# A change to a kernel

A Trainium2 kernel in raw Bass. Each change is traced through the code before it is run; then its result is given, and at the end why.

## The inputs

From the reference program:

~~~python
kernel_name = 'mk_audio_tower_d2_tok_audfeat256_r4_0ecc2e'
~~~

The reference program's inputs, by name, type and shape:

~~~text
x: float32 [8, 4, 750]
L0_tok_conv_w: float32 [9, 4, 4, 3]
L0_tok_conv_b: float32 [9, 4]
L0_tok_bn_gamma: float32 [9, 4]
L0_tok_bn_beta: float32 [9, 4]
L0_tok_bn_mean: float32 [9, 4]
L0_tok_bn_var: float32 [9, 4]
L0_tok_out_w: float32 [64, 4, 1]
L0_tok_out_b: float32 [64]
L0_attn_Q: float32 [8, 32, 64]
L0_attn_K: float32 [8, 32, 64]
L0_attn_VO: float32 [8, 64, 64]
L0_ffn_gate_w: float32 [64, 8]
L0_ffn_gate_b: float32 [8]
L0_ffn_w1: float32 [8, 64, 256]
L0_ffn_b1: float32 [8, 256]
L0_ffn_w2: float32 [8, 256, 64]
L0_ffn_b2: float32 [8, 64]
L1_attn_pos_phases: float32 [4096, 32]
L1_attn_window_deltas: float32 [5]
L1_attn_mc_w: float32 [64, 64]
L1_attn_mc_b: float32 [64]
L1_attn_hop_w1: float32 [96, 64]
L1_attn_hop_b1: float32 [64]
L1_attn_hop_w2: float32 [64, 132]
L1_attn_hop_b2: float32 [132]
L1_attn_cpe_w: float32 [64, 32]
L1_attn_cpe_b: float32 [32]
L1_attn_ve_w: float32 [64, 64]
L1_attn_ve_b: float32 [64]
L1_attn_kce_w: float32 [64, 64]
L1_attn_kce_b: float32 [64]
L1_attn_ksk_w1: float32 [128, 64]
L1_attn_ksk_b1: float32 [64]
L1_attn_ksk_w2: float32 [64, 32]
L1_attn_ksk_b2: float32 [32]
L1_attn_sg_w1: float32 [64, 32]
L1_attn_sg_b1: float32 [32]
L1_attn_sg_w2: float32 [32, 1]
L1_attn_sg_b2: float32 [1]
L1_attn_ln_g: float32 [64]
L1_attn_ln_b: float32 [64]
L1_attn_out_w: float32 [64, 64]
L1_attn_out_b: float32 [64]
L1_ffn_router_w1: float32 [64, 32]
L1_ffn_router_b1: float32 [32]
L1_ffn_router_w2: float32 [32, 6]
L1_ffn_router_b2: float32 [6]
L1_ffn_expert_w1: float32 [6, 64, 64]
L1_ffn_expert_b1: float32 [6, 64]
L1_ffn_expert_w2: float32 [6, 64, 64]
L1_ffn_expert_b2: float32 [6, 64]
L1_ffn_expert_w3: float32 [6, 64, 64]
L1_ffn_expert_b3: float32 [6, 64]
~~~

## The kernel

This version passes the check below. Parts that the changes do not touch are left out, as marked.

~~~python
from contextlib import ExitStack
import concourse.bass as bass
import numpy as np
from concourse import mybir
F32 = mybir.dt.float32
BF16 = mybir.dt.bfloat16
U32 = mybir.dt.uint32
ALU = mybir.AluOpType
ACT = mybir.ActivationFunctionType
AX = mybir.AxisListType.X
B, CIN, L, D = 8, 4, 750, 64
NP, NJ, R = 4, 6, 125
NT, NG = NP * NJ, NP * NJ * 2
HALF = L // 2
# ... lines 15 to 23 left out
PH, PP, WN = 4, 32, 5
# ... lines 25 to 33 left out
GB, CVB, KSB, TCB, WGB, OB, RB2, WD, OBX = (
    0, 8, 264, 392, 648, 658, 722, 728, 733)
NBIAS = 861
def build(nc, t, out):
    with ExitStack() as ctx:
        ctx.enter_context(nc.allow_non_contiguous_dma(reason="small weights are laid out on their way in"))
        def sb(name, shape, dt=F32):
            return ctx.enter_context(nc.sbuf_tensor(name, shape, dt))[tuple(slice(None) for _ in shape)]
        psum = ctx.enter_context(nc.psum_tensor("psum", [128, 8, 512], F32))
        bank = [psum[:, i, :] for i in range(8)]
        xbuf = nc.dram_tensor("expert_in", [E0 * ROWS, D], F32, kind="Internal").ap()
        ybuf = nc.dram_tensor("expert_out", [E0 * ROWS, D], F32, kind="Internal").ap()
        H = sb("H", [R, NP, NJ, 2, D])
        XN = sb("XN", [R, NP, NJ, 2, D])
        XT = sb("XT", [128, NP * L])
# ... lines 49 to 54 stand in the diff
        zero1 = sb("zero1", [128, 1])
        lnst = sb("lnst", [R, 4, NP, 2 * NJ])
        bias = sb("bias", [128, NBIAS])
        iota8 = sb("iota8", [R, 8])
        trig = sb("trig", [R, 2, NJ * PP + WN])
        halfpi = sb("halfpi", [128, 1])
        big = sb("big", [128, 2])
        WCOLS = [("gw", 16), ("hop1", 128), ("hop2", 264), ("wta", 320), ("ksk1", 128), ("ksm", 128), ("sg1", 64), ("ksk2", 64), ("sg2", 2), ("outw", 128),
                 ("rw1", 64), ("rw2", 12), ("b1", 16), ("b2", 4), ("e1b", 3), ("e2b", 6), ("kb", 1), ("sgb1", 1),
                 ("hopb", 1), ("rb1", 1), ("lng", 1), ("lnb", 1)]
        wall = sb("wall", [128, sum(n for _, n in WCOLS)])
        W, at = {}, 0
# ... lines 67 to 69 left out
        qkp = sb("qkp", [128, 2, 2, HEADS * QR])
        vox = sb("vox", [128, 4, 130])
        slot_in = sb("slot_in", [R, NG], U32)
        slot_out = sb("slot_out", [R, NG], U32)
        prob = sb("prob", [R, NG])
        pk = sb("pk", [R, NG])
        ASIZE = 37660
        arena = sb("arena", [128, ASIZE])
# ... lines 78 to 116 left out
        PPF = sb("PPF", [128, L])
# ... lines 118 to 150 left out
        HG, at = view(0, [2 * L])
        KG, at = view(at, [2 * L])
        SG, at = view(at, [2 * L])
        CX, at = view(at, [2 * L])
        CV1 = at + NJ * 256
        CV, at = view(at, [3 * NJ, 2, 2, D], parts=R)
        TC1 = at + 2 * NJ * 128
        CS0 = at
        TC, at = view(at, [6 * NJ, PH, PP], parts=R)
        TK1 = at + NJ * 128
        TK, at = view(at, [3 * NJ, 2, 2, PP], parts=R)
# ... lines 162 to 169 left out
        QQ = TC.rearrange("r g h p -> r g (h p)")
        FF = SC.rearrange("r g h p -> r g (h p)")
        QF, at = view(at, [8, 2 * R])
        PT, at = view(at, [4, 4, PH, PP], parts=R)
# ... lines 174 to 183 left out
        WG, at = view(at, [NJ, 10], parts=R)
# ... lines 185 to 208 left out
        S = {}
        def sem(*names):
            for n in names:
                S[n] = ctx.enter_context(nc.semaphore(n))
        sem(*[f"bank_full{i}" for i in range(8)], *[f"bank_free{i}" for i in range(8)])
        sem(*[f"{what}{k}" for k in range(4) for what in ("centred", "squared", "variance", "normed")])
        sem("dve_chain", "act_chain", "pool_chain", "rstd0")
        sem("zeroed", "dma_conv", "dma_weights", "consts", "w96", "conv_w", "bn_var", "bn_rstd",
            "conv_x", "vo_ready", "xbuf_zero",
            "ppt", "ppf", "trig_r", "trig_done")
# ... lines 219 to 227 stand in the diff
        full = [S[f"bank_full{i}"] for i in range(8)]
        free = [S[f"bank_free{i}"] for i in range(8)]
        jobs = {}
        def take(pe, name):
            k = len(jobs)
            jobs[name] = k
# ... lines 234 to 236 left out
        def filled(eng, name):
            k = jobs[name]
            eng.wait_ge(full[k % 8], k // 8 + 1)
            return bank[k % 8], free[k % 8]
        def emptied(eng, name):
            k = jobs[name]
            eng.wait_ge(free[k % 8], k // 8 + 1)
# ... lines 244 to 249 left out
        def phases_of(p, heads, keys):
            return (heads[:, held2(p)].rearrange("r g h p -> r (g h p)"),
                    keys[:, held(p)].rearrange("r j k a p -> r (j k a p)"))
        def over(ap, n, width):
            return ap.unsqueeze(2).to_broadcast([ap.shape[0], n, width])
# ... lines 255 to 266 left out
        mx, im, pos, sums, kept, sl, sx, tx, sy = (r1[:, i, :] for i in range(9))
# ... lines 268 to 273 left out
        events = [("places", 0), ("gathered", 0), ("centre", 1, 0), ("variance", 1, 0), ("transpose", 1, 0), ("mean", 0),
                  ("hidden", 0), ("gathered", 1), ("centre", 1, 1), ("variance", 1, 1), ("tokens", 0, 0), ("tokens", 0, 1),
                  ("transpose", 1, 1), ("widths", 0), ("sines", 0), ("mean", 1), ("weights", 0),
                  ("cosines", 0), ("chunk", 0)]
        for x in range(NT + 16):
# ... lines 279 to 287 left out
            if p + 1 < NP:
                events += [[("hidden", p + 1)], [("tokens", p + 1, 0)], [("tokens", p + 1, 1)],
                           [("widths", p + 1), ("sines", p + 1)], [("weights", p + 1), ("cosines", p + 1)],
# ... lines 291 to 377 left out
        before = [("proj", 0, 0, qk, th, a) for th in range(2) for qk in range(2) for a in range(2)]
# ... lines 379 to 381 left out
        after = [("out", b, j, h) for j in range(4, NJ) for h in range(2)]
# ... lines 383 to 453 left out
        def _(pe):
# ... lines 455 to 531 left out
            def ring(job):
# ... lines 533 to 586 left out
                elif kind == "pos":
                    b = job[1]
                    pe.wait_ge(S["onehot"], b + 1)
# ... lines 590 to 682 left out
            pe.wait_ge(S["w_late"], 16 * 3)
            def expert_in(e):
                emptied(pe, ("xbt", e, 0))
                emptied(pe, ("xbt", e, 1))
# ... lines 687 to 694 left out
            def expert_out(e):
                for a in range(2):
                    for fh in range(2):
                        for nn in range(2):
                            emptied(pe, ("h1", e, a, fh, nn))
# ... lines 700 to 707 left out
            def expert_back(e):
                emptied(pe, ("y", e, 0))
                emptied(pe, ("y", e, 1))
# ... lines 711 to 724 left out
            def hidden(p):
                for h in range(2):
                    emptied(pe, ("xt", 1, p, h))
                for th in range(2):
                    cols = slice(p * L + th * HALF, p * L + (th + 1) * HALF)
                    own = slice(p % 2 * L + th * HALF, p % 2 * L + (th + 1) * HALF)
                    for name, w in (("hop", W["hop1"]), ("sg", W["sg1"])):
                        ps, done = take(pe, (name, p, th))
                        pe.matmul(ps[0:w.shape[1], 0:HALF], w, XT[:, cols], start=True, stop=True).then_inc(done, 1)
                    if th == 0:
                        pe.wait_ge(S["cx"], p + 1)
                    ps, done = take(pe, ("ksk", p, th))
                    pe.matmul(ps[:, 0:HALF], W["ksk1"], XT[:, cols], start=True, stop=False)
                    pe.matmul(ps[:, 0:HALF], W["ksm"], CX[:, own], start=False, stop=True).then_inc(done, 1)
            def tokens(p, h):
                if h == 0:
# ... lines 741 to 756 stand in the diff
                    ps, done = take(pe, (name, p))
                    pe.matmul(ps[0:R, 0:2 * NJ], m[0:R, 0:R], GA[:, 0, 2 * NJ * p:2 * NJ * (p + 1)],
                              start=True, stop=True).then_inc(done, 1)
            def features(x):
                p, j = divmod(x, NJ)
                g = 2 * NJ * (p % 3) + 2 * j
# ... lines 763 to 768 left out
            def masked(x):
                p, j = divmod(x, NJ)
                g = 2 * NJ * (p % 3) + 2 * j
                for k in range(2):
                    ps, done = take(pe, ("sm", x, k))
                    for a in range(2):
                        if k == 0:
                            emptied(pe, ("qf", x, a))
# ... lines 777 to 779 left out
                if j < NJ - 1:
                    ps, done = take(pe, ("state", x))
                    for a in range(2):
                        for c in range(2):
                            last = pe.matmul(ps[64 * c:64 * c + 64, a * D:(a + 1) * D], FF[:, g + a, 64 * c:64 * c + 64],
                                             CV[:, g // 2, a, c, :], start=True, stop=True, tile_position=(0, 64 * c))
                    last.then_inc(done, 1)
            def retrieved(x):
                p, j = divmod(x, NJ)
                g = 2 * NJ * (p % 3) + 2 * j
                emptied(pe, ("sm", x, 0))
                emptied(pe, ("sm", x, 1))
# ... lines 792 to 794 left out
                for a in range(2):
                    o = ps[0:R, a * D:(a + 1) * D]
                    pe.matmul(o, SM[:, x % 4, 0, a, :], CV[:, g // 2, a, 0, :], start=True, stop=False)
                    last = pe.matmul(o, SM[:, x % 4, 1, a, :], CV[:, g // 2, a, 1, :], start=False, stop=(j == 0))
# ... lines 799 to 802 left out
            def product(p):
                pe.wait_ge(S["out_scaled"], 1)
                for h in range(2):
                    emptied(pe, ("xt", 2, p, h))
                for h in range(2):
                    ps, done = take(pe, ("product", p, h))
                    for n in range(3):
                        c = p * L + (3 * h + n) * R
                        last = pe.matmul(ps[0:R, n * 128:(n + 1) * 128], XT[:, c:c + R], W["outw"],
                                         start=True, stop=True)
                    last.then_inc(done, 1)
            def router(p):
                if p == 0:
                    pe.wait_ge(S["w_late"], 16 * 11)
                for th in range(2):
                    emptied(pe, ("xt", 3, p, th))
                for th in range(2):
                    cols = slice(p * L + th * HALF, p * L + (th + 1) * HALF)
                    ps, done = take(pe, ("rh", p, th))
                    pe.matmul(ps[0:64, 0:HALF], W["rw1"], XT[:, cols], start=True, stop=True).then_inc(done, 1)
            def logit(p):
                for th in range(2):
                    emptied(pe, ("rh", p, th))
# ... lines 826 to 842 left out
            def bias3():
                pe.wait_ge(S["b2_laid"], 1)
# ... lines 845 to 849 left out
            def layer1(k):
                p, th, ep = steps1[k]
                cols = slice(p * L + th * HALF, p * L + (th + 1) * HALF)
# ... lines 853 to 949 left out
        def _(sp):
# ... lines 951 to 982 left out
            sp.dma_start(w1p[0:64], t["L0_ffn_w1"][0:4].rearrange("e d f -> d e f")).then_inc(S["w_late"], 16)
            sp.dma_start(w1p[64:128], t["L0_ffn_w1"][4:8].rearrange("e d f -> d e f")).then_inc(S["w_late"], 16)
            sp.dma_start(w2e.rearrange("f e h d -> f (e h) d"),
                         t["L0_ffn_w2"].rearrange("e (h f) d -> f (e h) d", h=2)).then_inc(S["w_late"], 16)
            sp.wait_ge(S["scattered"], 16 * NG)
# ... lines 988 to 991 left out
            for e in range(4):
                emptied(sp, ("yb", e, 0))
                emptied(sp, ("yb", e, 1))
                sp.dma_start(ybuf[2 * e * ROWS:2 * (e + 1) * ROWS].rearrange("(r c) d -> r (c d)", r=128),
                             XB[:, e].rearrange("r c x -> r (c x)")).then_inc(S["y_stored"], 16)
            sp.wait_ge(S["late_zero"], 1)
            for a in range(2):
                r = slice(64 * a, 64 * a + 64)
                w2 = t["L1_ffn_expert_w2"].rearrange("(ep e) d h -> e d ep h", e=2)
                sp.dma_start(e1w[r].rearrange("d ep (e h) -> d (ep e) h", e=2),
                             t["L1_ffn_expert_w1"].rearrange("e d h -> d e h")).then_inc(S["w_late"], 16)
                sp.dma_start(e2w[r], w2[a]).then_inc(S["w_late"], 16)
                sp.dma_start(e3w[r].rearrange("d ep e h -> d (ep e) h"),
                             t["L1_ffn_expert_w3"].rearrange("e d h -> d e h")).then_inc(S["w_late"], 16)
                sp.dma_start(b3r[70 * a:70 * a + E1], t["L1_ffn_expert_b3"]).then_inc(S["w_late"], 16)
            for n in range(2 * NP):
                p, th = divmod(n, 2)
                emptied(sp, ("yt", n))
# ... lines 1010 to 1014 left out
        def _(pool):
            n_ = [0]
            def link(ins):
                n_[0] += 1
                ins.then_inc(S["pool_chain"], 1)
                pool.wait_ge(S["pool_chain"], n_[0])
# ... lines 1021 to 1039 left out
                               pattern=[[-1, 128]], channel_multiplier=1).then_inc(S["consts"], 1)
            pool.affine_select(out=triu[:, :], in_=triu[:, :], compare_op=ALU.is_ge, fill=0.0, base=0,
                               pattern=[[1, 128]], channel_multiplier=-1)
            pool.memset(zero1[:, :], 0.0)
            pool.memset(wearly, 0.0)
            pool.memset(qload, 0.0)
            pool.memset(wall[:, :], 0.0)
# ... lines 1047 to 1052 stand in the diff
                      allow_small_or_imprecise_dtypes=True).then_inc(S["consts"], 1)
            pool.wait_ge(S["bn_var"], 1)
            pool.tensor_tensor(bn[:, 1, :], bn[:, 0, :], mhalf[0:96, 0:NB], ALU.pow).then_inc(S["bn_rstd"], 1)
            pool.wait_ge(S["vo_ready"], 1)
            for h2 in range(2):
                v = vox[:, :, 65 * h2 + 64:65 * h2 + 65]
                ins = pool.affine_select(out=v, in_=v, compare_op=ALU.not_equal, fill=1.0, base=-(63 + 64 * h2),
# ... lines 1060 to 1077 left out
            for job in order:
# ... lines 1079 to 1120 left out
                elif kind == "choose":
                    b = job[1]
                    pool.wait_ge(S["onehot"], b + 1)
# ... lines 1124 to 1132 left out
                elif kind == "slots":
# ... lines 1134 to 1146 left out
                elif kind == "scatter":
# ... lines 1148 to 1150 left out
                    pool.indirect_dma_start(out=xbuf, out_offset=bass.IndirectOffsetOnAxis(ap=slot_in[:, g:g + 1],
                                                                                           axis=0),
                                            in_=XN[:, p, j, a, :], in_offset=None, bounds_check=E0 * ROWS - 1,
                                            oob_is_err=False).then_inc(S["scattered"], 16)
            pool.memset(big[:, 0:1], 1.0e4).then_inc(S["big"], 1)
            pool.memset(big[:, 1:2], -1.0e4).then_inc(S["big"], 1)
# ... lines 1157 to 1164 left out
            pool.iota(out=pos1, pattern=[[1, L]], base=1, channel_multiplier=0,
                      allow_small_or_imprecise_dtypes=True).then_inc(S["pos"], 1)
# ... lines 1167 to 1173 left out
            for event in events:
                kind, x = event[0:2]
                if kind == "weights":
                    g = slice(2 * NJ * x, 2 * NJ * (x + 1))
                    pool.wait_ge(S["gc"], x + 1)
                    link(pool.tensor_tensor(GA[:, 5, g], GA[:, 4, g], mhalf[0:R, 0:2 * NJ], ALU.pow))
                    pool.tensor_scalar(GA[:, 5, g], GA[:, 5, g], RS, None, ALU.mult).then_inc(S["rg"], 1)
# ... lines 1181 to 1184 left out
                elif kind == "room":
                    k = jobs[("ao", NT - 1)]
                    pool.wait_ge(full[k % 8], k // 8 + 1)
                    pool.memset(b3r, 0.0).then_inc(S["late_zero"], 1)
# ... lines 1189 to 1202 left out
                    pool.tensor_scalar(W["e2b"], W["e2b"], -1.0, None, ALU.mult).then_inc(S["b2_laid"], 1)
        @block.scalar
        def _(act):
            for i in range(NB):
# ... lines 1207 to 1209 left out
                act.activation(xr, ps[0:96, 0:SEG], ACT.Relu, bias=W96[:, PAR + i:PAR + i + 1]).then_inc(done, 1)
                if i == 4:
                    for qk in range(2):
                        for a in range(2):
                            ps, done = filled(act, ("qkp", qk, a))
                            act.wait_ge(S["zeroed"], 1)
                            act.activation(qkp[:, a, qk, :], ps[:, 0:256], ACT.Copy).then_inc(done, 1)
                if i == 5:
                    ps, done = filled(act, "kcet")
                    act.activation(W["kcet"][0:64, 0:64], ps[0:64, 0:64], ACT.Copy)
                    act.activation(W["kcet"][0:64, 64:128], ps[0:64, 0:64], ACT.Copy).then_inc(done, 1)
                    ps2, done2 = filled(act, "kb")
                    act.activation(W["kb"], ps2[:, 0:1], ACT.Identity, bias=W["kb1"]).then_inc(done2, 1)
# ... lines 1223 to 1236 left out
            for n, (half, s) in enumerate(halves):
                if n % 2:
                    ps, done = filled(act, ("h0", half, s))
                    act.activation(H[:, :, 2 * s + half].rearrange("r p a d -> r a p d"),
                                   ps[0:R, :].rearrange("r (a p d) -> r a p d", a=2, p=NP), ACT.Copy).then_inc(done, 1)
# ... lines 1242 to 1258 left out
            act.activation(trig[:, 0, :], trig[:, 0, :], ACT.Sin, bias=halfpi[0:R, :], scale=-1.0)\
               .then_inc(S["trig_done"], 1)
            to_xt(0, 0)
            def projected(job):
# ... lines 1263 to 1265 left out
                act.activation((QH if qk == 0 else KH)[:, p + NP * a, g, th * HALF:(th + 1) * HALF],
                               ring_bank[k % RB][:, 0:HALF], ACT.Copy,
# ... lines 1268 to 1275 left out
            def ctx_out(m):
# ... lines 1277 to 1280 left out
                act.activation(CT[:, b % 2, hp, th * THIRD:(th + 1) * THIRD], ctx_bank[:, 0:THIRD], ACT.Copy)\
                   .then_inc(S["ctx_out"], 1)
            def copied(job):
# ... lines 1284 to 1288 left out
                act.activation(OC[:, n % 2, 4 * h:4 * h + 4, :], ring_bank[k % RB][0:R, 0:4 * (D + 1)]
                               .rearrange("r (h c) -> r h c", c=D + 1), ACT.Copy).then_inc(ring_free[k % RB], 1)
            def weigh(b):
                act.wait_ge(S["route_ld"], b + 1)
                act.activation(LD, LD, ACT.Exp).then_inc(S["route_ex"], 1)
# ... lines 1294 to 1309 left out
            def copy_out(name, dst):
                ps, done = filled(act, name)
                k = jobs[name]
                act.activation(dst, ps[0:dst.shape[0], 0:dst.shape[1]], ACT.Copy).then_inc(done, 1)
            for e in range(4):
                copy_out(("xbt", e, 0), XBT[:, e, 0:CH])
            for kind, e in ffn_order:
                if kind == "h1":
                    for fh in range(2):
                        for nn in range(2):
                            ps, done = filled(act, ("h1", e, 0, fh, nn))
                            act.activation(HM[:, e % 2, 0, fh, nn * CH:(nn + 1) * CH], ps[:, 0:CH], ACT.Relu,
                                           bias=W["b1"][:, 2 * e + fh:2 * e + fh + 1]).then_inc(done, 1)
                elif kind == "y":
                    for nn in range(2):
                        ps, done = filled(act, ("y", e, nn))
                        act.activation(YT[:, e, nn * CH:(nn + 1) * CH], ps[:, 0:CH], ACT.Identity,
                                       bias=W["b2"][:, e:e + 1]).then_inc(done, 1)
                else:
                    copy_out(("yb", e, 0), XB[0:RW, e, 0:4, :].rearrange("r c d -> r (c d)"))
            def hidden(p):
                for th in range(2):
                    own = slice(p % 2 * L + th * HALF, p % 2 * L + (th + 1) * HALF)
                    emptied(act, ("hop", p, th))
                    act.activation(HG[:, own], HG[:, own], ACT.Gelu).then_inc(S["hop_act"], 1)
# ... lines 1335 to 1345 stand in the diff
                act.activation(GA[:, 0, g].rearrange("r (n c) -> r n c", c=2), WG[:, :, 8:10], ACT.Tanh, scale=0.5)\
                   .then_inc(S["gate_tanh"], 1)
            def window(p):
# ... lines 1349 to 1355 stand in the diff
                act.wait_ge(S["sines"], 2 * (p + 1))
                for i, x in enumerate(phases_of(p, TC, TK)):
                    act.activation(x, x, ACT.Abs).then_inc(S["absd"], 1)
                for i, x in enumerate(phases_of(p, TC, TK)):
                    act.wait_ge(S["absd"], 2 * p + i + 1)
                    act.activation(x, x, ACT.Sin, bias=halfpi[0:R, :], scale=-PI).then_inc(S["cosines"], 1)
            def memory_features(q):
# ... lines 1363 to 1365 left out
                act.wait_ge(S["rg"], p + 1)
                act.wait_ge(S["gate"], p + 1)
                for n in range(4):
                    v = CV[:, tiles.start + n // 2, n % 2, 1, :]
                    act.activation(v, v, ACT.Copy, scale=GA[:, 0, 4 * q + n:4 * q + n + 1])
                act.wait_ge(S["prod"], q + 1)
                for n in range(4):
                    key = 4 * (tiles.start + n // 2) + n % 2
                    act.activation(QQ[:, g.start + n, 64:128].rearrange("r (i p) -> r i p", i=2), KS[:, :, key, :],
                                   ACT.Copy, scale=GA[:, 5, 4 * q + n:4 * q + n + 1])
                for i, x in ((0, TK), (1, SK)):
                    act.activation(FF[:, g, 64 + 32 * i:96 + 32 * i].rearrange("r (j a) p -> r j a p", a=2),
                                   x[:, tiles, 1], ACT.Copy)
                    last = act.activation(FF[:, g, 32 * i:32 * i + 32].rearrange("r (j a) p -> r j a p", a=2),
                                          trig[:, i, 2 * c * PP:(2 * c + 2) * PP]
                                          .rearrange("r (j p) -> r j p", p=PP)
                                          .unsqueeze(2).to_broadcast([R, 2, 2, PP]), ACT.Copy)
                last.then_inc(S["memory"], 1)
            def feature_tiles(x):
                for a in range(2):
                    ps, done = filled(act, ("qf", x, a))
# ... lines 1387 to 1389 left out
                    act.activation(QF[:, (2 * x + a) % 8, :], ps[:, 0:2 * R], ACT.Copy).then_inc(done, 1)
            def retrieved_out(x):
                p, j = divmod(x, NJ)
                ps, done = filled(act, ("ret", x))
                act.wait_ge(S["h_pre"], p + 1)
                act.activation(XN[:, p, j].rearrange("r a d -> r (a d)"), ps[0:R, 0:128], ACT.Copy)\
                   .then_inc(done, 1)
            def router_hidden(p):
                for th in range(2):
                    ps, done = filled(act, ("rh", p, th))
# ... lines 1400 to 1402 left out
                    act.activation(RH[0:64, p % 2, th * HALF:(th + 1) * HALF], ps[0:64, 0:HALF], ACT.Relu,
                                   bias=W["rb1"][0:64, :]).then_inc(done, 1)
# ... lines 1405 to 1412 left out
            def gate_tiles(p):
# ... lines 1414 to 1416 left out
                for th in range(2):
                    ps, done = filled(act, ("gt", p, th))
# ... lines 1419 to 1421 left out
                    act.activation(GT[:, p % 2, th * HALF:(th + 1) * HALF], ps[:, 0:HALF], ACT.Copy).then_inc(done, 1)
            def hidden1(k):
                ep = steps1[k][2]
                for a in range(2):
                    ps, done = filled(act, ("l1", k, a))
# ... lines 1427 to 1429 left out
                    act.activation(H1[(2 * k + a) % 4], ps[:, 0:HALF], ACT.Relu, bias=W["e1b"][:, ep:ep + 1])\
                       .then_inc(done, 1)
            def summed(n):
                ps, done = filled(act, ("l3", n, 0))
# ... lines 1434 to 1436 left out
                act.activation(YS[:, n % 2, :], ps[:, 0:HALF], ACT.Copy).then_inc(done, 1)
            def gates_out(k):
                for a in range(2):
                    ps, done = filled(act, ("gate", k, a))
                    if k >= 2:
                        emptied(act, ("l2", k - 2, a))
                    act.activation(GS[(2 * k + a) % 4], ps[:, 0:HALF], ACT.Copy).then_inc(done, 1)
            act.wait_ge(S["dma_weights"], 16 * len(wd))
            act.activation(QF[:, 0, 0:R], ones[:, 0:R], ACT.Copy, scale=W["lnb"]).then_inc(S["shift_rows"], 1)
            k = jobs["out_bias"]
            act.wait_ge(full[k % 8], k // 8 + 1)
            act.activation(W["outw"], W["outw"], ACT.Copy, scale=W["lng"]).then_inc(S["out_scaled"], 1)
            for event in events:
                kind, x = event[0:2]
                if kind == "centre":
                    squares(x, event[2], xn_flat(event[2]))
                elif kind == "transpose":
# ... lines 1454 to 1461 stand in the diff
                    sines(x)
                elif kind == "cosines":
                    cosines(x)
                elif kind == "chunk":
                    memory_features(x)
                elif kind == "features":
# ... lines 1468 to 1486 left out
        def _(dve):
            n_ = [0]
            def link(ins):
                n_[0] += 1
                ins.then_inc(S["dve_chain"], 1)
                dve.wait_ge(S["dve_chain"], n_[0])
            link(dve.memset(Fw, 0.0))
            ps, done96 = filled(dve, "w96")
# ... lines 1495 to 1511 left out
            link(dve.tensor_tensor(bn[:, 2, :], W96[:, PAR + 2 * NB:PAR + 3 * NB], bn[:, 0, :], ALU.subtract))
            dve.sem_inc(S["w96"], 1)
            dve.sem_inc(done96, 1)
            for i in range(NB):
# ... lines 1516 to 1518 left out
                if i == 5:
                    dve.wait_ge(S["dma_prep"], 16 * len(prep))
                    for h2 in range(2):
                        r = slice(64 * h2, 64 * h2 + 64)
                        last = dve.tensor_tensor(vox[r, :, 65 * h2:65 * h2 + D], voload[r, 0], voload[r, 1],
                                                 ALU.subtract)
                    last.then_inc(S["vo_ready"], 1)
                emptied(dve, ("conv", i))
# ... lines 1527 to 1529 left out
                if i == 6:
                    x0, x1 = phases, trig[:, 0, :]
                    dve.tensor_scalar(x0[:, NJ * PP:], bias[0:R, WD:WD + WN], 0.1, None, ALU.mult)
                    link(dve.tensor_copy(x0[:, 0:NJ * PP], ppx.rearrange("r j p -> r (j p)")))
                    link(dve.tensor_scalar(x1, x0, 1.0 / (2 * np.pi), MAGIC, ALU.mult, ALU.add))
                    link(dve.tensor_scalar(x1, x1, MAGIC, None, ALU.subtract))
# ... lines 1536 to 1539 left out
            for n, (half, s) in enumerate(halves):
                if n % 2 == 0:
                    ps, done = filled(dve, ("h0", half, s))
# ... lines 1543 to 1583 left out
            for job in order:
# ... lines 1585 to 1615 left out
                elif job[0] == "logits":
                    dve.tensor_tensor(LG, ps[0:R, 0:NJ * E0].rearrange("r (g e) -> r g e", e=E0),
                                      rows(bias[0:R, GB:GB + E0], NJ), ALU.add).then_inc(done, 1)
                    ring_emptied(dve, job)
                elif job[0] == "choose":
                    link(dve.reduce_max(mx, LG, AX))
                    dve.tensor_tensor(LD, LG, over(mx, NJ, E0), ALU.subtract).then_inc(S["route_ld"], 1)
# ... lines 1623 to 1625 left out
                    dve.tensor_tensor(OH, rows(iota8, NJ), over(im, NJ, E0), ALU.is_equal).then_inc(S["onehot"], 1)
                elif job[0] == "pos":
# ... lines 1628 to 1630 left out
                    dve.wait_ge(S["route_ex"], b + 1)
                    dve.reduce_sum(pos, PX, AX)
# ... lines 1633 to 1663 left out
            def copy_out(name, dst):
                ps, done = filled(dve, name)
# ... lines 1666 to 1669 left out
            for kind, e in ffn_order:
                if kind == "h1":
                    for fh in range(2):
                        for nn in range(2):
                            ps, done = filled(dve, ("h1", e, 1, fh, nn))
# ... lines 1675 to 1679 left out
            dve.wait_ge(S["big"], 2)
            def routed(p):
# ... lines 1682 to 1686 left out
                above, below = (PT.rearrange("r n g h p -> r (n g h p)")[:, 768 * n:768 * n + 768] for n in range(2))
                dve.tensor_scalar(above, yf, 0.0, 1.0e4, ALU.is_gt, ALU.mult)
                link(dve.tensor_scalar(below, yf, 0.0, 1.0e4, ALU.is_lt, ALU.mult))
                dve.tensor_tensor(above, above, below, ALU.subtract)
# ... lines 1691 to 1693 left out
            def residual(p):
# ... lines 1695 to 1697 left out
                dve.tensor_tensor(v, v, rows(bias[0:R, OBX:OBX + 128], NJ), ALU.add).then_inc(S["h_pre"], 1)
            def running_mean(p):
                for h in range(2):
                    emptied(dve, ("xt", 1, p, h))
                cols, own = slice(p * L, (p + 1) * L), slice(p % 2 * L, p % 2 * L + L)
                link(dve.tensor_tensor_scan(CX[:, own], ones[:, 0:1].to_broadcast([128, L]), XT[:, cols], 0.0,
                                            ALU.mult, ALU.add))
                dve.tensor_tensor(CX[:, own], CX[:, own], pos1, ALU.mult).then_inc(S["cx"], 1)
            def hop_hidden(p):
                for th in range(2):
                    ps, done = filled(dve, ("hop", p, th))
# ... lines 1709 to 1729 stand in the diff
                    link(dve.tensor_scalar(hdl, hdl, -0.5, None, ALU.mult))
                w = WS[:, 48 * p:48 * p + 48]
                g = slice(2 * NJ * p, 2 * NJ * (p + 1))
                dve.wait_ge(S["gate_tanh"], p + 1)
                dve.tensor_scalar(GA[:, 0, g], GA[:, 0, g], 0.5, 0.5, ALU.mult, ALU.add).then_inc(S["gate"], 1)
                link(dve.tensor_scalar(w, w, 1.1, None, ALU.add))
# ... lines 1736 to 1738 left out
                dve.tensor_tensor(WE, over(w, 48, WN), rows(hdl, 48), ALU.mult).then_inc(S["warg"], 1)
            def weights(p):
                wa = [WA[:, i, 48 * p:48 * p + 48] for i in (0, 1, 3, 2)]
                dve.wait_ge(S["wexp"], p + 1)
# ... lines 1743 to 1751 left out
                dve.tensor_tensor(wa[0], wa[0], wa[2], ALU.mult).then_inc(S["wab"], 1)
                ps, done = filled(dve, ("gcum", p))
                ps2, done2 = filled(dve, ("gtot", p))
                g = slice(2 * NJ * p, 2 * NJ * (p + 1))
                dve.tensor_copy(GA[:, 2, g], ps2[0:R, 0:2 * NJ]).then_inc(done2, 1)
                emptied(dve, ("gtot", p))
# ... lines 1758 to 1761 left out
                link(dve.tensor_tensor(GA[:, 3, g], GA[:, 3, g], GA[:, 2, g], ALU.subtract))
                dve.tensor_tensor(GA[:, 4, g], ps[0:R, 0:2 * NJ], GA[:, 3, g], ALU.add).then_inc(done, 1)
                emptied(dve, ("gcum", p))
                dve.tensor_scalar(GA[:, 4, g], GA[:, 4, g], 1.0, None, ALU.max).then_inc(S["gc"], 1)
            def chunk(q):
# ... lines 1767 to 1769 left out
                dve.wait_ge(S["wab"], p + 1)
                cs = CS[:, :, 4 * g.start:4 * g.start + 16, :]
                t4 = PT.rearrange("r i g h p -> r i (g h) p")
# ... lines 1773 to 1777 left out
                dve.tensor_tensor(t4[:, 0], t4[:, 0], t4[:, 1], ALU.subtract)
                link(dve.tensor_tensor(t4[:, 2], t4[:, 2], t4[:, 3], ALU.add))
                h4 = PT.rearrange("r (n i) g h p -> r n i g (h p)", i=2)[:, :, 0]
# ... lines 1781 to 1791 left out
                dve.tensor_tensor(QQ[:, g, 0:32], UT[:, 0], UT[:, 1], ALU.subtract)
                dve.tensor_tensor(QQ[:, g, 32:64], UT[:, 2], UT[:, 3], ALU.add).then_inc(S["qf_ready"], 1)
            mask = triu[0:R, 0:R].unsqueeze(1).to_broadcast([R, 2, R])
            def masked(x):
                p, j = divmod(x, NJ)
                for k2 in range(2):
                    ps, done = filled(dve, ("sm", x, k2))
# ... lines 1799 to 1803 left out
                if j < NJ - 1:
                    ps, done = filled(dve, ("state", x))
# ... lines 1806 to 1815 left out
            def choices(p):
                ps, done = filled(dve, ("lg", p))
                link(dve.tensor_tensor(GL, ps[0:R, 0:ng * E1].rearrange("r (g e) -> r g e", e=E1),
                                       rows(bias[0:R, RB2:RB2 + E1], ng), ALU.add))
# ... lines 1820 to 1822 left out
                dve.tensor_tensor(GE, GL, over(m1, ng, E1), ALU.subtract).then_inc(S["route1"], 1)
# ... lines 1824 to 1829 left out
                dve.tensor_tensor(d2, m2, m1, ALU.subtract).then_inc(S["route1"], 1)
# ... lines 1831 to 1834 left out
            def route(p):
# ... lines 1836 to 1838 left out
                link(dve.tensor_scalar(x2, x2, 1.0, None, ALU.subtract))
# ... lines 1840 to 1856 left out
            def gated(k):
# ... lines 1858 to 1861 left out
                if k == 0:
                    dve.wait_ge(S["b2_laid"], 1)
                for a in range(2):
                    emptied(dve, ("gate", k, a))
                    h, done = filled(dve, ("l2", k, a))
# ... lines 1867 to 1872 left out
            def summed(n):
                emptied(dve, ("l3", n, 0))
                ps, done = filled(dve, ("l3", n, 1))
                dve.tensor_tensor(YS[:, n % 2, :], YS[:, n % 2, :], ps[:, 0:HALF], ALU.add).then_inc(done, 1)
            def added(n):
                p, th = divmod(n, 2)
                ps, done = filled(dve, ("yt", n))
                v = H[:, p, 3 * th:3 * th + 3].rearrange("r j a d -> r (j a d)")
                dve.tensor_tensor(v, v, ps[0:R, 0:3 * 128], ALU.add).then_inc(done, 1)
            ps, done = filled(dve, "out_bias")
            link(dve.tensor_tensor(bias[0:R, OBX:OBX + 128].rearrange("r (a d) -> r a d", a=2),
                                   ps[0:R, 0:128].rearrange("r (a d) -> r a d", a=2),
                                   rows(bias[0:R, OB:OB + D], 2), ALU.add))
            dve.sem_inc(S["out_bias"], 1)
            dve.sem_inc(done, 1)
            for event in events:
                kind, x = event[0:2]
# ... lines 1890 to 1895 stand in the diff
                    running_mean(x)
# ... lines 1897 to 1904 stand in the diff
                    weights(x)
                elif kind == "chunk":
                    chunk(x)
                elif kind == "masked":
                    masked(x)
                elif kind == "product":
                    p = event[2]
                    for h in range(2):
                        ps, done = filled(dve, ("product", p, h))
# ... lines 1914 to 1916 left out
                elif kind == "centre":
                    p = event[2]
                    for i in range(NJ if x == 2 else 0):
                        emptied(dve, ("ret", NJ * p + i))
                    for h in range(2 if x == 3 else 0):
                        emptied(dve, ("product", p, h))
                    centre(x, p, pairs(XN if x == 2 else H, p), pairs(XN, p))
                elif kind == "variance":
                    variance(x, event[2])
                elif kind == "logit":
                    choices(x)
                    if not x:
                        ps, done = filled(dve, ("b3",))
                        dve.wait_ge(S["w_late"], 16 * 11)
# ... lines 1931 to 1963 left out
~~~

## The check

Each version is built for the chip and then run in the instruction-level simulator with its race detector on. The run must end, and the outputs must be finite and agree with the reference within bounds. A version can fail by a data race, a semaphore race, a deadlock, NaN or inf, wrong values, a read of memory that it has not written, or a refusal by the build. The simulator fills memory that was never written with NaN and refuses most reads of bytes that still belong to an earlier tile.

## Change 1, to the kernel above

~~~diff
--- before.py
+++ after.py
@@ -49,6 +49,8 @@
         ident = sb("ident", [128, 128])
         identb = sb("identb", [128, 128], BF16)
         onesb = sb("onesb", [128, 128], BF16)
+        rowsel = sb("rowsel", [96, 128], BF16)
+        BT = sb("BT", [96, 650], BF16)
         triu = sb("triu", [128, 128])
         ones = sb("ones", [128, 128])
         mhalf = sb("mhalf", [128, 64])
@@ -219,9 +221,9 @@
         sem("ring_full", "ring_free0", "ring_free1", "ring_free2", "ring_free3", "v_ready", "mx_ready", "shift_in", "shift_dma0", "shift_dma1",
             "st_done", "exp_done", "pv_done", "ctx_out",
             "att_h", "rc_ready", "lnb_sum", "lnb_x", "lnb_ssq", "lnb_done", "onehot_sum", "pos_ready", "memory", "big_set", "dma_prep")
-        sem("gate_tanh", "late_zero", "b2_laid", "w_late", "big", "route_ld", "route_ex", "onehot", "slots", "scattered", "xb_loaded0", "xb_loaded1", "xb_loaded2", "xb_loaded3",
+        sem("gate_tanh", "token_bias", "late_zero", "b2_laid", "w_late", "big", "route_ld", "route_ex", "onehot", "slots", "scattered", "xb_loaded0", "xb_loaded1", "xb_loaded2", "xb_loaded3",
             "y_stored", "gathered0", "gathered1", "gathered2", "gathered3",
-            "pos", "cx", "hop_act", "tanh", "width", "gate", "warg", "wexp", "wab", "gc", "rg", "sines", "absd",
+            "pos", "cx", "hop_act", "width", "gate", "warg", "wexp", "wab", "gc", "rg", "sines", "absd",
             "cosines", "prod", "qf_ready", "state", "h_pre", "lnx",
             "route1", "route1_ex", "route1_pad", "select", "shift_rows", "out_bias", "out_scaled", "stored")
         gathered = [S["gathered0"], S["gathered1"], S["gathered2"], S["gathered3"]]
@@ -741,16 +743,19 @@
                     for th in range(2):
                         emptied(pe, ("ksk", p, th))
                     pe.wait_ge(S["hop_act"], 2 * (p + 1))
+                    if p == 0:
+                        pe.wait_ge(S["token_bias"], 1)
                 for i in range(NJ * p + 3 * h, NJ * p + 3 * h + 3):
                     cols = slice(i * R, (i + 1) * R)
                     own = slice((i - p // 2 * 2 * NJ) * R, (i - p // 2 * 2 * NJ + 1) * R)
                     ps, done = take(pe, ("tok", i))
                     pe.matmul(ps[0:R, 0:320], XT[:, cols], W["wta"], start=True, stop=True)
-                    pe.matmul(ps[0:R, 320:384], KG[:, own], W["ksk2"], start=True, stop=True).then_inc(done, 1)
+                    pe.matmul(ps[0:R, 320:384], KG[:, own], W["ksk2"], start=True, stop=True)
+                    pe.matmul(ps[0:R, 0:384], rowsel[:, 0:R], BT[:, 0:384], start=False, stop=True).then_inc(done, 1)
                     ps, done = take(pe, ("ao", i))
                     pe.matmul(ps[0:R, 0:264], HG[:, own], W["hop2"], start=True, stop=True)
-                    pe.matmul(ps[0:R, 264:266], SG[0:64, own], W["sg2"][0:64, :], start=True, stop=True)\
-                        .then_inc(done, 1)
+                    pe.matmul(ps[0:R, 264:266], SG[0:64, own], W["sg2"][0:64, :], start=True, stop=True)
+                    pe.matmul(ps[0:R, 0:266], rowsel[:, 0:R], BT[:, 384:650], start=False, stop=True).then_inc(done, 1)
             def gate_sums(p):
                 pe.wait_ge(S["gate"], p + 1)
                 for name, m in (("gcum", triu), ("gtot", ones)):
@@ -1047,6 +1052,9 @@
             pool.memset(vox[:, :, :], 0.0).then_inc(S["zeroed"], 1)
             pool.memset(zeros, 0.0).then_inc(S["zeroed"], 1)
             pool.wait_ge(S["consts"], 2)
+            pool.memset(rowsel[:, :], 0.0)
+            for n in range(3):
+                link(pool.memset(rowsel[32 * n:32 * n + 1, :], 1.0))
             pool.memset(onesb[:, :], 1.0)
             pool.tensor_copy(identb[:, :], ident[:, :]).then_inc(S["consts"], 1)
             pool.iota(out=iota8[:, :], pattern=[[1, E0]], base=-E0, channel_multiplier=0,
@@ -1335,11 +1343,19 @@
                     for name, dst, b_, w in (("sg", SG, W["sgb1"], 64), ("ksk", KG, W["kb"], 128)):
                         ps, done = filled(act, (name, p, th))
                         act.activation(dst[0:w, own], ps[0:w, 0:HALF], ACT.Gelu, bias=b_[0:w, :]).then_inc(done, 1)
+            def tokens_out(p, h):
+                for i in range(NJ * p + 3 * h, NJ * p + 3 * h + 3):
+                    n = NJ * (p % 3) + i - NJ * p
+                    ps, done = filled(act, ("tok", i))
+                    act.activation(CV[:, n].rearrange("r a c d -> r (a c d)"), ps[0:R, 0:256], ACT.Copy)
+                    act.activation(TK[:, n].rearrange("r k a p -> r (k a p)"), ps[0:R, 256:384], ACT.Tanh)\
+                       .then_inc(done, 1)
+                    ps, done = filled(act, ("ao", i))
+                    act.activation(TC[:, 2 * n:2 * n + 2].rearrange("r g h p -> r (g h p)"), ps[0:R, 0:256], ACT.Tanh)
+                    act.activation(WG[:, i - NJ * p], ps[0:R, 256:266], ACT.Copy).then_inc(done, 1)
             def squash(p):
                 for i in range(NJ * p, NJ * p + NJ):
                     emptied(act, ("ao", i))
-                for x in phases_of(p, TC, TK):
-                    act.activation(x, x, ACT.Tanh).then_inc(S["tanh"], 1)
                 act.activation(WS[:, 48 * p:48 * p + 48].rearrange("r (n c) -> r n c", c=8), WG[:, :, 0:8], ACT.Tanh, scale=0.5)\
                    .then_inc(S["width"], 1)
                 g = slice(2 * NJ * p, 2 * NJ * (p + 1))
@@ -1349,7 +1365,9 @@
                 act.wait_ge(S["warg"], p + 1)
                 act.activation(WE, WE, ACT.Exp).then_inc(S["wexp"], 1)
             def sines(p):
-                act.wait_ge(S["tanh"], 2 * (p + 1))
+                for i in range(NJ * p, NJ * p + NJ):
+                    emptied(act, ("tok", i))
+                    emptied(act, ("ao", i))
                 for x, y in zip(phases_of(p, TC, TK), phases_of(p, SC, SK)):
                     act.activation(y, x, ACT.Sin, scale=PI_IN).then_inc(S["sines"], 1)
             def cosines(p):
@@ -1454,8 +1472,10 @@
                     to_xt(x, event[2])
                 elif kind == "hidden":
                     hidden(x)
-                elif kind == "tokens" and event[2] == 1:
-                    squash(x)
+                elif kind == "tokens":
+                    tokens_out(x, event[2])
+                    if event[2]:
+                        squash(x)
                 elif kind == "widths":
                     window(x)
                 elif kind == "sines":
@@ -1709,21 +1729,14 @@
                     own = slice(p % 2 * L + th * HALF, p % 2 * L + (th + 1) * HALF)
                     dve.tensor_tensor(HG[:, own], ps[:, 0:HALF], PPF[:, th * HALF:(th + 1) * HALF], ALU.add)\
                        .then_inc(done, 1)
-            def tokens_out(p, h):
-                for i in range(NJ * p + 3 * h, NJ * p + 3 * h + 3):
-                    n = NJ * (p % 3) + i - NJ * p
-                    ps, done = filled(dve, ("tok", i))
-                    dve.tensor_tensor(CV[:, n].rearrange("r a c d -> r (a c d)"), ps[0:R, 0:256],
-                                      bias[0:R, CVB:CVB + 256], ALU.add)
-                    dve.tensor_tensor(TK[:, n].rearrange("r k a p -> r (k a p)"), ps[0:R, 256:384],
-                                      bias[0:R, KSB:KSB + 128], ALU.add).then_inc(done, 1)
-                    ps, done = filled(dve, ("ao", i))
-                    dve.tensor_tensor(TC[:, 2 * n:2 * n + 2].rearrange("r g h p -> r (g h p)"), ps[0:R, 0:256],
-                                      bias[0:R, TCB:TCB + 256], ALU.add)
-                    if p and i == NJ * p:
-                        dve.wait_ge(S["gate"], p)
-                    dve.tensor_tensor(WG[:, i - NJ * p], ps[0:R, 256:266], bias[0:R, WGB:WGB + 10], ALU.add)\
-                       .then_inc(done, 1)
+            def token_bias():
+                left = PT.rearrange("r n g h p -> r (n g h p)")[:, 0:650]
+                link(dve.tensor_copy(BT, bias[0:96, CVB:CVB + 650]))
+                link(dve.tensor_tensor(left[0:96], bias[0:96, CVB:CVB + 650], BT, ALU.subtract))
+                dve.tensor_copy(BT[32:64], left[32:64])
+                link(dve.tensor_copy(BT[64:96], left[64:96]))
+                link(dve.tensor_tensor(left[64:96], left[64:96], BT[64:96], ALU.subtract))
+                dve.tensor_copy(BT[64:96], left[64:96]).then_inc(S["token_bias"], 1)
             def widths(p):
                 if p == 0:
                     link(dve.tensor_tensor(hdl, bias[0:R, WD:WD + WN], bias[0:R, WD:WD + WN], ALU.mult))
@@ -1890,6 +1903,7 @@
                 if kind == "places":
                     dve.wait_ge(S["pos"], 1)
                     link(dve.reciprocal(pos1, pos1))
+                    token_bias()
                 elif kind == "gathered":
                     routed(x)
                 elif kind == "mean":
@@ -1897,8 +1911,6 @@
                     residual(x)
                 elif kind == "hidden":
                     hop_hidden(x)
-                elif kind == "tokens":
-                    tokens_out(x, event[2])
                 elif kind == "widths":
                     widths(x)
                 elif kind == "weights":
~~~

### Trace

1. The diff, hunk by hunk.
- SBUF: adds `rowsel` [96,128] and `BT` [96,650], both bf16.
- Semaphores: adds `token_bias`, drops `tanh`.
- PE `tokens`: waits `token_bias` at p=0, h=0. Each of the banks "tok" and "ao" gets a third matmul with `start=False`, and `done` moves onto it.
- Pool: memsets `rowsel` to 0, then sets rows 0, 32 and 64 to 1.
- ACT: a new `tokens_out` evacuates both banks into CV, TK, TC and WG, with Tanh on TK and TC. `squash` loses its two Tanh passes, and `sines` waits on `emptied` for tok and ao.
- ACT event loop: `tokens` events with h=0 now do work too.
- DVE: `tokens_out` is replaced by `token_bias`, called at "places"; the tokens branch is removed.

2. Size and operands. `rowsel` costs 256 bytes per partition and `BT` 1300, about 1.5 KiB; the left-out lines prevent a total. `rowsel[:, 0:R]` is [96,125] and `BT[:, 0:384]` is [96,384]: contraction 96, output [125,384], which matches `ps[0:R, 0:384]`. For ao, columns 384:650 are 266 wide, matching `ps[0:R, 0:266]`. Outputs of 384 and 266 fp32 fit a 512-column bank. Both operands are bf16, and PSUM stays fp32.

3. Does the column layout of `BT` agree with the biases? CVB=8, KSB=264, TCB=392, WGB=648, and WGB ends at 658, so 658-8=650. Tok takes CV 256 plus KS 128 = 384; ao takes TC 256 plus WG 10 = 266. It agrees.

4. Arithmetic of `token_bias`. First `BT` = bf16(bias) on rows 0:96, then `left` = bias - BT. Rows 32:64 of `BT` receive bf16(left). Rows 64:96 receive the same, are subtracted from `left`, and finally hold the second residual. `rowsel` picks rows 0, 32 and 64, so the sum is a three-term bf16 expansion of the bias. Each dependent read follows a `link`, which waits on `dve_chain`; the unlinked copy to `BT[32:64]` touches rows which no later line reads on DVE. The last copy increments `token_bias` after it in the queue. This gives bias to well below fp32-visible error for the check.

5. Who writes `rowsel` before PE reads it? Pool, with `link` waits after each row memset. Pool later executes `memset(big...)` with increments of "big"; DVE has `dve.wait_ge(S["big"], 2)` before its events, then runs `token_bias`, whose increment PE awaits. The chain Pool, DVE, PE orders the bytes. The full memset ahead of the row memsets is on the same engine, and each partition belongs to one Q7 core, so row 0, 32 or 64 is rewritten by the core that zeroed it.

6. PSUM bits for bank "tok", first trip p=0, h=0, i=0. Three matmuls go into one bank:
`pe.matmul(ps[0:R, 0:320], XT[:, cols], W["wta"], start=True, stop=True)`
`pe.matmul(ps[0:R, 320:384], KG[:, own], W["ksk2"], start=True, stop=True)`
`pe.matmul(ps[0:R, 0:384], rowsel[:, 0:R], BT[:, 0:384], start=False, stop=True)`
Does the third add to the first two? The Trainium skill on PSUM states that a matmul opening a group clears the written bits over the whole 2 KiB bank in each 32-partition quadrant its output touches, not only in its own columns, and that a matmul without that flag overwrites where the bit is clear. R=125 touches all four quadrants in every one of these matmuls.
- After matmul 1: bits set for columns 0:320, data = XT·wta.
- After matmul 2: all bits of the bank cleared, then 320:384 set. Data in 0:320 remains, bits clear.
- Matmul 3: columns 320:384 accumulate; columns 0:320 have clear bits and are overwritten with bias alone.
So CV (columns 0:256) and half of TK (256:320) hold only the bias. PE matmuls complete in program order, so no schedule changes this.

7. Bank "ao", same trip. `ps[0:R, 0:264]` with HG·hop2 opens with `start=True`; `ps[0:R, 264:266]` with SG·sg2 opens again and clears bits for 0:264; the third matmul over 0:266 overwrites 0:264 with bias. TC (0:256) and the eight width columns of WG (256:264) lose their data. Only the two gate columns 264:266 accumulate. A middle trip (p=1, i=8) and the last (p=3, i=23) run the same three calls, so every tile is affected.

8. Was the earlier code exposed to this? It never issued a `start=False` after the second opener in these banks; clearing bits keeps data, and DVE simply read it. In `retrieved`, the `a` groups run one after another, each opener followed by its own accumulations. The bit clearing therefore matters first in this change.

9. The moved evacuation. ACT reads PSUM at any dtype and writes SBUF; `filled` waits on the third matmul's `done`. Tok's single increment rides the second ACT instruction, the Tanh; in a FIFO engine it follows the Copy. The deleted DVE wait on `gate` guarded WG against ACT's reads in `squash`; writer and those printed readers are now both on ACT, and between one p and the next stands ACT's wait on `warg` in `window`, which DVE raises after its `gate_tanh` wait. `sines` waits for tok and ao of its six tiles before reading TK and TC, replacing `tanh`. `squash` waits for ao before reading WG. No printed cycle: DVE's `token_bias` at "places" waits only `pos`, issued by Pool before its events.

10. `left` uses PT, 650 of 2048 columns, at "places", earlier than `routed`. Might an expert buffer of the first layer still live in those arena bytes? The views and Pool's waits before `pos1` are in left-out lines, so this stays undecided.

11. Weighing. Step 10 is only a possible race. Steps 6 and 7 hold on every schedule: finite bias constants replace the token projections in 320 of 384 and 264 of 266 columns, so values, keys and phases do not depend on the input. The overwritten data stays finite and initialised, so neither NaN nor an unwritten read is expected. The forecast is wrong values.

Verdict before the run: it gives wrong values (chance of passing: 5 in 100).

### Result

The version failed with a data race.

~~~text
RaceCondition: Single-core race (core 0)
WRITE(rowsel) without proper synchronization with prior op WRITE(rowsel) which is Pool instruction #32, but this WRITE is only synchronized with Pool instructions through #24.
Prior Instruction I-9593 :  PL Memset wait:S[consts]>=2 out=[dt.bfloat16@rowsel_set:[[128, 96], [1, 128]]] mode=Const constant=0 
Current Instruction I-9594 :  PL Memset out=[dt.bfloat16@rowsel_set:[[128, 1], [1, 128]]] mode=Const constant=16256  update:S[pool_chain]++1
~~~

## Trying a fix

The message sets Pool #32, the memset of all of `rowsel` to 0 (I-9593), against I-9594, the memset of row 0 to 1.0, synchronized with Pool only through #24. `link` waits after each row memset, but nothing waits on `pool.memset(rowsel[:, :], 0.0)` before the first; step 5 wrongly accepted queue order. A `link` there must supply that wait. Steps 6 and 7 found a second fault: `start=True` on `ksk2` and `sg2` clears the other columns' bits before the bias arrives. Closing each group with its own bias, as `retrieved` does per `a`, cures both banks. Step 10's early use of PT is likely also unsafe, resting on left-out lines; `token_bias` belongs after `routed(0)`, which already overwrites those columns.

~~~diff
--- before.py
+++ after.py
@@ -750,11 +750,13 @@
                     own = slice((i - p // 2 * 2 * NJ) * R, (i - p // 2 * 2 * NJ + 1) * R)
                     ps, done = take(pe, ("tok", i))
-                    pe.matmul(ps[0:R, 0:320], XT[:, cols], W["wta"], start=True, stop=True)
-                    pe.matmul(ps[0:R, 320:384], KG[:, own], W["ksk2"], start=True, stop=True)
-                    pe.matmul(ps[0:R, 0:384], rowsel[:, 0:R], BT[:, 0:384], start=False, stop=True).then_inc(done, 1)
+                    pe.matmul(ps[0:R, 0:320], XT[:, cols], W["wta"], start=True, stop=False)
+                    pe.matmul(ps[0:R, 0:320], rowsel[:, 0:R], BT[:, 0:320], start=False, stop=True)
+                    pe.matmul(ps[0:R, 320:384], KG[:, own], W["ksk2"], start=True, stop=False)
+                    pe.matmul(ps[0:R, 320:384], rowsel[:, 0:R], BT[:, 320:384], start=False, stop=True).then_inc(done, 1)
                     ps, done = take(pe, ("ao", i))
-                    pe.matmul(ps[0:R, 0:264], HG[:, own], W["hop2"], start=True, stop=True)
-                    pe.matmul(ps[0:R, 264:266], SG[0:64, own], W["sg2"][0:64, :], start=True, stop=True)
-                    pe.matmul(ps[0:R, 0:266], rowsel[:, 0:R], BT[:, 384:650], start=False, stop=True).then_inc(done, 1)
+                    pe.matmul(ps[0:R, 0:264], HG[:, own], W["hop2"], start=True, stop=False)
+                    pe.matmul(ps[0:R, 0:264], rowsel[:, 0:R], BT[:, 384:648], start=False, stop=True)
+                    pe.matmul(ps[0:R, 264:266], SG[0:64, own], W["sg2"][0:64, :], start=True, stop=False)
+                    pe.matmul(ps[0:R, 264:266], rowsel[:, 0:R], BT[:, 648:650], start=False, stop=True).then_inc(done, 1)
             def gate_sums(p):
                 pe.wait_ge(S["gate"], p + 1)
@@ -1053,5 +1055,5 @@
             pool.memset(zeros, 0.0).then_inc(S["zeroed"], 1)
             pool.wait_ge(S["consts"], 2)
-            pool.memset(rowsel[:, :], 0.0)
+            link(pool.memset(rowsel[:, :], 0.0))
             for n in range(3):
                 link(pool.memset(rowsel[32 * n:32 * n + 1, :], 1.0))
@@ -1904,7 +1906,8 @@
                     dve.wait_ge(S["pos"], 1)
                     link(dve.reciprocal(pos1, pos1))
-                    token_bias()
                 elif kind == "gathered":
                     routed(x)
+                    if x == 0:
+                        token_bias()
                 elif kind == "mean":
                     running_mean(x)
~~~

The new `link` makes Pool wait for the zero memset before row 0 is set. Each bias matmul now meets bits set by its own opener, and a later opener clears only finished groups. `token_bias` still precedes the first tokens event, so its wait adds no cycle. SBUF is unchanged. The remaining risk is the evacuation moved to ACT, whose ordering against earlier readers of CV, TK and TC rests partly on left-out lines; passing is more likely than not. Chance of passing: 70 in 100.

The patched version passed the check.

The pass shows that the check accepts the `link` with the regrouped matmuls; the patched version was not run on a chip. The wait orders the reported write pair, as the check asks. No run tried the matmul edit or the move of `token_bias` alone; the move rests on a guess at left-out lines, so no run shows it needed. The regrouping gives up the single bias matmul per bank: each bank now takes four matmuls instead of three.

## Why change 1 failed

The rule behind the message is that two overlapping Pool writes need a completion wait or an explicit drain between them; queue order does not count, and a `link` waits after the instruction it wraps. Before the change there was no `rowsel`: DVE added the biases in `tokens_out`.

The second rule is the Trainium skill's on PSUM: an opener clears the written bits of the whole bank in the quadrants it touches, so a group must be complete before the next opener that touches its quadrants of that bank.

On a chip the reported pair probably does no harm: both operands start at partition 0, so core 0 writes row 0 twice, and the Trainium skill on GPSIMD says a core begins the next instruction after finishing its share. Rows 32 and 64 start at other partitions, so core 0 would rewrite what other cores zeroed, but the `link` wait after row 0 comes first, and completion needs all eight cores. The checker alone objects to this pair.

The trace in hindsight. Step 5 went wrong: "row 0, 32 or 64 is rewritten by the core that zeroed it". The claim is false for two rows: cores count from the operand's start partition, so core 0 writes rows 32 and 64, zeroed by other cores. The printed code showed the need for a wait: `link(pool.tensor_tensor(GA[:, 5, g], ...))` puts one before the next Pool instruction on the same bytes, while the full memset of `rowsel` has none.

Step 11 then ranked only the PSUM fault and the `left` buffer, with no place for this race, which ended the run first. It also overstates that keys do not depend on the input: by step 6 columns 320:384 accumulate, so the other half of TK still would.

Steps 6 and 7 follow from that PSUM rule, but the failing run did not reach those values, and no run had the race cured with that matmul order kept. The patched version lacks that fault: each bias matmul accumulates onto its own group before the next opener.

To carry over. When a Pool write is followed by another Pool access to some of the same bytes, look for a wait on the first one's completion, or an explicit drain, between the two, since the check asks for one; a `link` on the second comes too late. Count Q7 cores from each operand's start partition to see whether a chip needs the wait too.
